# A change to a kernel

A Trainium2 kernel in raw Bass. Each change is traced through the code before it is run; then its result is given, and at the end why.

## The inputs

The reference program's inputs, by name, type and shape:

~~~text
x: float32 [1250, 1024]
src: int32 [40000]
dst: int32 [40000]
L0_gnn_W1: float32 [1024, 1500]
L0_gnn_b1: float32 [1500]
L0_gnn_W2: float32 [1500, 1024]
L0_gnn_b2: float32 [1024]
L0_ffn_W: float32 [1024, 1024]
L0_ffn_Wp: float32 [256, 1024]
L0_ffn_bp: float32 [256]
L0_ffn_sim: float32 [256, 4]
L0_ffn_temp: float32 [1]
L0_ffn_Wd0: float32 [1, 1024]
L0_ffn_Wu0: float32 [1024, 1]
L0_ffn_Wd1: float32 [2, 1024]
L0_ffn_Wu1: float32 [1024, 2]
L0_ffn_Wd2: float32 [4, 1024]
L0_ffn_Wu2: float32 [1024, 4]
L0_ffn_Wd3: float32 [8, 1024]
L0_ffn_Wu3: float32 [1024, 8]
~~~

## The kernel

This version passes the check below. Parts that the changes do not touch are left out, as marked.

~~~python
from contextlib import ExitStack
from math import sqrt
import numpy as np
import concourse.bass as bass
from concourse import mybir
ALU = mybir.AluOpType
ACT = mybir.ActivationFunctionType
F32 = mybir.dt.float32
F16 = mybir.dt.float16
I32 = mybir.dt.int32
AX_X = mybir.AxisListType.X
P = 128
N = 1250
D = 1024
MID = 1500
E = 40000
PROJ = 256
RANKS = (1, 2, 4, 8)
NEXP = len(RANKS)
R = sum(RANKS)
PD = PROJ + R
CLAMP_MAX = float(np.log(1.0 / 0.01))
NT = -(-N // P)
FT = D // P
MT = -(-MID // P)
W = 32
NWIN = NT * P // W
WPT = P // W
KEYS = NT * W
NCH = -(-E // P)
CG = -(-NCH // P)
CROWS = CG * P
DSPLIT = [(0, 417), (417, 417), (834, 416)]
MIDP = MT * P
HALF = MIDP // 2
GP = 96
X_SCALE = 1024.0
T1_SCALE = 8.0
KG = 4
KRING = 16
SRING = 32
SLOTS = MT + 1
def rows(t, n):
    return min(P, n - t * P)
def window_slots():
    out = []
    for w in range(NWIN):
        u0, u1 = (min(1.0, sqrt(v * W / N)) for v in (w, w + 1))
        p = u1 - u0
        out.append(int(E * p + 5 * sqrt(E * p * (1 - p)) + P - 2) // P + 1)
    return out
WSLOTS = window_slots()
WFIRST = [sum(WSLOTS[:w]) for w in range(NWIN + 1)]
NSLOT = WFIRST[NWIN]
assert NSLOT <= 512
NG = -(-NSLOT // KG)
NBLK = -(-NSLOT // P)
REST_WINS = [w for w in range(NWIN) if P * WSLOTS[w] + 1 > 2048]
REST_TILES = 1 + max(REST_WINS) // WPT
assert REST_WINS == list(range(WPT * REST_TILES))
FSLOT = 24
NF = -(-NSLOT // FSLOT)
AHEAD = 5
def feature_pieces(i):
    out, c, end = [], i * FSLOT, min((i + 1) * FSLOT, NSLOT)
    while c < end:
        n = min(end - c, P - c % P)
        out.append((c // P, c % P, n, (c - i * FSLOT) * P))
        c += n
    return out
def by_group(pairs):
    out = {NG: []}
    for group, item in pairs:
        out.setdefault(min(group, NG), []).append(item)
    return out
def tile_ends(tiles, later):
    return [(WFIRST[WPT * g + WPT + (g < REST_TILES)] // KG + later, g) for g in tiles]
ACT_STATS = 6
STATS_AT = by_group((2 + 6 * t, t) for t in range(ACT_STATS))
BN_AT = by_group((6 + 8 * (t - ACT_STATS), t) for t in range(ACT_STATS, NT))
STATS_END = 36
POOL_LO = 7
BATCHES = ((0, 2), (2, 4), (4, 6), (6, 8), (8, 9), (9, 10))
DEG_AT = by_group(tile_ends(range(NT), 3))
OUT_AT = by_group(tile_ends(range(NT), 4))
VAL_AT, HI_AT = (by_group((max(STATS_END + 8, group) + 2 * (g - b0), g) for b0, b1 in BATCHES for g in range(b0, b1)
                          for group, _ in tile_ends([b1 - 1], later)) for later in (11, 10))
SQ_A = 6
SQ_GROUPS = [44 + 8 * i for i in range(SQ_A)]
SQ_AT = by_group((group, i) for i, group in enumerate(SQ_GROUPS))
LOAD_AT = {}
for i, group in enumerate(SQ_GROUPS):
    LOAD_AT.setdefault(min(NF - 1, group // (FSLOT // KG) + 2), []).append(i + 2)
SQ1_AT = {0: range(SQ_A, SQ_A + 3), 1: range(SQ_A + 3, SQ_A + 7), 2: range(SQ_A + 7, 2 * FT)}
W1_AT = {f: range(*v) for f, v in {3: (0, 2), 4: (2, 5), 5: (5, 9), 6: (9, 12), 7: (12, 16)}.items()}
W2_AT = {7: (0, 1, 2), 8: (3, 4, 5), 9: (6, 7, 8), 10: (9, 10), 11: (11,)}
def build(nc, x, src_rows, dst_rows, ranges, line, member, W1, b1, W2, b2, WT, WpdT, bp, simT, temp, WuT, out):
    with ExitStack() as ctx:
        def sb(name, shape, dt):
            return ctx.enter_context(nc.sbuf_tensor(name, shape, dt))
        def sem(name):
            return ctx.enter_context(nc.semaphore(name))
# ... lines 103 to 107 left out
            def __init__(self, arena, size):
                self.arena, self.at, self.size = arena, 0, size
            def take(self, n, dt=F16):
                words = n * (2 if dt != F16 else 1)
                v = self.arena[:, self.at:self.at + words]
                self.at += words
                assert self.at <= self.size, (self.at, self.size)
                return v if dt == F16 else v.bitcast(dt)
# ... lines 116 to 180 left out
        ones = sb("ones", [P, P], F32)
# ... lines 182 to 189 left out
        flag_i = sb("flag_i", [1, 2], I32)
        cols = sb("cols", [P, 176], F32)
        used_cols = [0]
        def col(n):
            used_cols[0] += n
            assert used_cols[0] <= 176
            return cols[:, used_cols[0] - n:used_cols[0]]
        cmin, cmax, bcol, badc = col(CG), col(CG), col(2), col(2)
        xsum, xss, nmean, rstd = col(NT), col(NT), col(NT), col(NT)
        isd, xscale, xbias = col(NT), col(NT), col(NT)
        degv, ntmp, minus_half = col(NT), col(5), col(NT)
        eps_c, bigc, temp_c, tempe = col(1), col(2), col(1), col(1)
        b1c, b1s = col(MT), col(MT)
        small = sb("small", [P, 320], F32)
        used_small = [0]
        def sm(n):
            used_small[0] += n
            assert used_small[0] <= 320
            return small[:, used_small[0] - n:used_small[0]]
# ... lines 209 to 214 left out
        stats, mv, lnr = sm(12), sm(2), sm(4)
        W1_, B1_, T1_, W2_, H_, PD_, WW_, WU_ = range(8)
        Z_, G_ = B1_, T1_
        C_H, C_P, C_B, C_L = range(4)
# ... lines 219 to 222 left out
        bank = [ctx.enter_context(nc.psum_tensor(f"bank{i}", [P, 512], F32)) for i in range(8)]
        rest_dram = nc.dram_tensor("adj_rest_dram", (P, NT * NT * P), F16, kind="Internal").ap()
        S = {}
        class Sems:
            def __getitem__(self, name):
                if name not in S:
                    S[name] = sem(name)
                return S[name]
        S_ = Sems()
# ... lines 232 to 236 left out
        class Link:
            def __init__(self, eng, s):
                self.eng, self.s, self.n = eng, S_[s], 0
            def __call__(self, ins):
                self.n += 1
                ins.then_inc(self.s, 1)
                self.eng.wait_ge(self.s, self.n)
        loads = [("sq", "W1", k, h * HALF, HALF) for k in range(FT) for h in range(2)]
        loads += [("split", "W1", k, h * HALF, HALF) for k in range(FT) for h in range(2)]
# ... lines 246 to 254 left out
        for kind, *_ in loads:
            squares.append(squares[-1] + (kind == "sq"))
        def stage_freed(eng, i):
            if loads[i][0] == "sq":
                eng.wait_ge(S_["stage_sq"], squares[i + 1])
            else:
                eng.wait_ge(S_["stage_lo"], i + 1 - squares[i + 1])
        def places(a, k, c0):
            if a == "W1":
                v = arena3[:, :].rearrange("p (s h k n) -> p s h k n", s=SLOTS, h=2, k=FT)
                q = slice(1 + c0 // P, 1 + (c0 + HALF) // P)
                return v[:, q, 0, k, :], v[:, q, 1, k, :], W1_
            if a == "W2":
                return w2_slot[k][:, 0, :], w2_slot[k][:, 1, :], W2_
            if a == "Wpd":
                return wpd_hi[:, k, :], wpd_lo[:, k, :], PD_
            return w_hi[:, k, :], w_lo[:, k, :], WW_
        NCONST = 12
        block = ctx.enter_context(nc.Block())
        @block.sync
        def _(sp):
            sp.dma_start(dst_i[:], dst_rows.rearrange("(j p) e -> p j e", p=P)).then_inc(S_["edges_in"], 16)
            sp.dma_start(src_i[:], src_rows.rearrange("(j p) e -> p j e", p=P)).then_inc(S_["edges_in"], 16)
            sp.dma_start(rng_sb[0:NWIN, :], ranges).then_inc(S_["ranges_in"], 16)
# ... lines 279 to 283 left out
            def load(i):
                kind, a, k, c0, n = loads[i]
                if i >= 2:
                    stage_freed(sp, i - 2)
                m = rows(k, nrows[a])
                sp.dma_start(stage[0:m, i % 2, 0:n], dram[a][k * P:k * P + m, c0:c0 + n])\
                    .then_inc(stage_in[i % 2], 16)
# ... lines 291 to 318 left out
        def _(gp):
# ... lines 320 to 326 left out
            for o, pattern, base, mult in ((win_edge[:], [[W, 2]], 0, W), (chunk_row[:], [[P, CG]], 0, 1),
                                           (chunk_up, [[1, CROWS]], 1, 0), (chunk_down, [[-1, CROWS]], CROWS, 0),
                                           (iota16[:], [[1, KEYS]], 0, 0), (win_key[:], [[KEYS, NWIN]], 0, 0)):
                gp.iota(o, pattern, base=base, channel_multiplier=mult,
                        allow_small_or_imprecise_dtypes=True).then_inc(S_["consts"], 1)
            for o, v in ((zero16[:], 0.0), (ones16[:], 1.0), (ones[:], 1.0)):
                gp.memset(o, v).then_inc(S_["consts"], 1)
            gp.wait_ge(S_["cleared"], 6)
            gp.dma_start(b1c, b1).then_inc(S_["b1_in"], 16)
            gp.memset(feat_rows, 1.0).then_inc(S_["feat_ones"], 1)
            gp.wait_ge(S_["feat_ones"], 1)
            def source_lo(g):
                m = rows(g, N)
                gp.wait_ge(S_["xhi_made"], g + 1)
                gp.tensor_tensor(xs_lo[0:m, g, :], x_raw[0:m, g, :], xs_hi[0:m, g, :], ALU.subtract)\
                    .then_inc(S_["xlo_made"], 1)
            glink = Link(gp, "link_g")
            def invert_root(square, out, tmp):
                glink(gp.tensor_tensor(out, square, minus_half[:, 0:square.shape[1]], ALU.pow))
                glink(gp.tensor_tensor(tmp, out, out, ALU.mult))
                glink(gp.tensor_tensor(tmp, tmp, square, ALU.mult))
                glink(gp.tensor_scalar(tmp, tmp, -0.5, 1.5, ALU.mult, ALU.add))
                glink(gp.tensor_tensor(out, out, tmp, ALU.mult))
            def invert_std():
                gp.wait_ge(S_["x_ss"], ACT_STATS)
                gp.wait_ge(S_["bn_made"], NT - ACT_STATS)
                glink(gp.tensor_scalar(xss, xss, 1.0 / D, 1e-5, ALU.mult, ALU.add))
                invert_root(xss, rstd, xsum)
            def factors(b):
                c = slice(*BATCHES[b])
                gp.wait_ge(S_["degree_out"], c.stop)
                glink(gp.tensor_scalar(degv[:, c], degv[:, c], 1.0, None, ALU.max))
                invert_root(degv[:, c], isd[:, c], ntmp[:, 0:c.stop - c.start])
                glink(gp.tensor_tensor(xscale[:, c], isd[:, c], rstd[:, c], ALU.mult))
                glink(gp.tensor_scalar(xscale[:, c], xscale[:, c], X_SCALE, None, ALU.mult))
                gp.tensor_tensor(xbias[:, c], xscale[:, c], nmean[:, c], ALU.mult).then_inc(S_["factors_made"], 1)
            def sources():
                invert_std()
                lo = 0
                for b, (first, _) in enumerate(BATCHES):
                    factors(b)
                    while lo < min(first - 1, POOL_LO):
                        source_lo(lo)
                        lo += 1
                for g in range(lo, POOL_LO):
                    source_lo(g)
            rest_f32 = adj_rest.rearrange("p t d -> p (t d)").bitcast(F32)
            gp.memset(rest_f32, 0.0).then_inc(S_["rest_zero"], 1)
            gp.wait_ge(S_["flag_set"], 1)
            bad = gp.value_load(flag_i[0:1, 0:1], min_val=0, max_val=2 * NWIN)
            with gp.If(bad == 0):
                sources()
                gp.wait_ge(S_["rest_made"], len(REST_WINS))
            with gp.Else():
                gp.wait_ge(S_["rest_made"], NWIN)
# ... lines 382 to 390 left out
            for t in range(NT):
                m = rows(t, N)
                gp.wait_ge(xr_in[t], 16)
                gp.tensor_tensor(x2[0:m, t, :], x2[0:m, t, :], row_bc[0:m, 0:D], ALU.add).then_inc(S_["x2_b"], 1)
            gp.wait_ge(S_["x2_b"], NT)
            gp.dma_start(sim_bc[:], simT.partition_broadcast(P)).then_inc(S_["sim_in"], 16)
# ... lines 397 to 411 left out
        def _(dve):
            V = nc.vector
            link = Link(dve, "link_v")
            for o, v in ((cols[:], 0.0), (small[:], 0.0), (gate[:], 0.0), (start16, 1.0)):
                V.memset(o, v).then_inc(S_["cleared"], 1)
            dve.wait_ge(S_["cleared"], 4)
            V.memset(eps_c, 1e-5).then_inc(S_["cleared"], 1)
            V.memset(minus_half, -0.5).then_inc(S_["cleared"], 1)
            dve.wait_ge(S_["edges_in"], 32)
            V.tensor_reduce(cmin, dst_i, AX_X, ALU.min)
# ... lines 422 to 441 left out
            dve.wait_ge(S_["flag_sum"], 1)
            V.tensor_copy(flag_i[0:1, 0:1], bank[7][0:1, 0:1]).then_inc(S_["flag_set"], 1)
            dve.wait_ge(S_["sources_cut"], 1)
            V.tensor_scalar(src_low, sq_i, 15, None, ALU.bitwise_and).then_inc(S_["sources_cut"], 1)
# ... lines 446 to 453 left out
            V.tensor_scalar(up_i, src_i, P.bit_length() - 1, None, ALU.logical_shift_right)
            link(V.tensor_scalar(dst_i, dst_i, W - 1, None, ALU.bitwise_and))
            V.scalar_tensor_tensor(keys[:, 0], up_i, float(W), dst_i, ALU.mult, ALU.add).then_inc(S_["keys_ready"], 1)
            dve.wait_ge(S_["flag_set"], 1)
            def x_val(g):
                m = rows(g, N)
                dve.wait_ge(S_["factors_made"], 1 + [g < b1 for _, b1 in BATCHES].index(True))
                V.tensor_scalar(x_raw[0:m, g, :], x_raw[0:m, g, :], xscale[0:m, g:g + 1], xbias[0:m, g:g + 1],
                                ALU.mult, ALU.add).then_inc(S_["xval_made"], 1)
            def invert_root(root, square, out, tmp, link):
                link(V.reciprocal(out, root))
                link(V.tensor_tensor(tmp, out, out, ALU.mult))
                link(V.tensor_tensor(tmp, tmp, square, ALU.mult))
                link(V.tensor_scalar(tmp, tmp, -0.5, 1.5, ALU.mult, ALU.add))
                link(V.tensor_tensor(out, out, tmp, ALU.mult))
            def source_lo(g):
                m = rows(g, N)
                dve.wait_ge(S_["xhi_made"], g + 1)
                V.tensor_tensor(xs_lo[0:m, g, :], x_raw[0:m, g, :], xs_hi[0:m, g, :], ALU.subtract)\
                    .then_inc(S_["xlo_made_v"], 1)
            def x_stats(t, link):
                m = rows(t, N)
                dve.wait_ge(x_in[t], 16)
                for j in range(2):
                    ins = V.bn_stats(stats[0:m, 6 * j:6 * j + 6], x_raw[0:m, t, j * 512:(j + 1) * 512])
                link(ins)
                link(V.bn_aggr(mv[0:m, :], stats[0:m, :].rearrange("p (a b) -> p a b", a=2)))
                V.tensor_scalar(nmean[0:m, t:t + 1], mv[0:m, 0:1], -1.0, None, ALU.mult)
                V.tensor_scalar(xss[0:m, t:t + 1], mv[0:m, 1:2], float(D), None, ALU.mult).then_inc(S_["bn_made"], 1)
            def short_path():
                link = Link(dve, "link_fast")
                dve.wait_ge(S_["turned"], 1)
                V.tensor_copy(key_col[:, 0:NSLOT], bank[4][:, 0:NSLOT]).then_inc(S_["turned_used"], 1)
                dve.wait_ge(S_["turned_used"], 1)
                for w in range(NWIN):
                    for n in range(WFIRST[w], WFIRST[w + 1]):
                        if n % KG == 0:
                            for t in BN_AT.get(n // KG, ()):
                                x_stats(t, link)
                            for g in VAL_AT.get(n // KG, ()):
                                x_val(g)
                        if n % KG == 0 and n >= KRING:
                            dve.wait_ge(S_["key_used"], (n - KRING) // KG + 1)
                        ins = V.tensor_scalar(key_hot[:, n % KRING, :], iota16[:], float(KEYS * w),
                                              key_col[:, n:n + 1], ALU.add, ALU.is_equal)
                        if n % KG == KG - 1 or n == NSLOT - 1:
                            ins.then_inc(S_["key_made"], 1)
                for g in VAL_AT[NG]:
                    x_val(g)
                for g in range(POOL_LO, NT):
                    source_lo(g)
            def long_path():
                link = Link(dve, "link_slow")
                for i, c in enumerate((key_col, src_col)):
                    dve.wait_ge(S_["turned"], i + 1)
                    V.tensor_copy(c[:, 0:CROWS], bank[4 + i][:, 0:CROWS]).then_inc(S_["turned_used"], 1)
                dve.wait_ge(S_["turned_used"], 2)
                with dve.Fori(0, NWIN) as w:
                    with dve.Fori(0, NCH) as c:
                        dve.wait_ge(S_["slow_used"], w * NCH + c + 1)
                        V.tensor_scalar(src_hot[:, 0, :], iota16[:, 0:P], src_col[:, bass.ds(c, 1)], None, ALU.is_equal)
                        V.tensor_scalar(key_hot[:, 0, :], iota16[:], win_key[:, bass.ds(w, 1)],
                                        key_col[:, bass.ds(c, 1)], ALU.add, ALU.is_equal)\
                            .then_inc(S_["slow_made"], 1)
                for t in range(ACT_STATS, NT):
                    x_stats(t, link)
                for g in range(NT):
                    x_val(g)
                for g in range(POOL_LO, NT):
                    source_lo(g)
            bad = dve.value_load(flag_i[0:1, 0:1], min_val=0, max_val=2 * NWIN)
            with dve.If(bad == 0):
                short_path()
            with dve.Else():
                long_path()
            link(V.tensor_scalar(xss, degv, 2048.0, None, ALU.is_gt))
            V.tensor_reduce(bigc[:, 0:1], xss, AX_X, ALU.max).then_inc(S_["big_col"], 1)
            for j in range(3):
                if j == 2:
                    dve.wait_ge(S_["bcast_made"], 1)
                for i in range(4 * j, min(4 * j + 4, NT)):
                    ins = V.tensor_scalar(val[:, j % 2, (i % 4) * P:(i % 4 + 1) * P], ident[:], isd[:, i:i + 1],
                                          None, ALU.mult)
                ins.then_inc(S_["diag_made"], 1)
                if j == 0:
                    dve.wait_ge(S_["big_sum"], 1)
                    V.tensor_copy(flag_i[0:1, 1:2], bank[6][0:1, 0:1]).then_inc(S_["big_set"], 1)
            def pow2(cs, link):
                link(V.tensor_scalar(bound[:, cs], bound[:, cs], 1e-30, None, ALU.max))
                link(V.tensor_scalar(ipw.bitcast(I32)[:, cs], bound.bitcast(I32)[:, cs], 0x7F800000, None,
                                     ALU.bitwise_and))
                link(V.tensor_scalar(pw.bitcast(I32)[:, cs], ipw.bitcast(I32)[:, cs], -1.0, float(268 << 23),
                                     ALU.mult, ALU.add))
                link(V.tensor_scalar(ipw.bitcast(I32)[:, cs], ipw.bitcast(I32)[:, cs], float(-(14 << 23)), None,
                                     ALU.add))
            def split_lo(i):
                kind, a, k, c0, n = loads[i]
                m = rows(k, nrows[a])
                dve.wait_ge(S_["stage_hi"], i + 1 - squares[i + 1])
                hi, lo, p = places(a, k, c0)
                src = stage[0:m, i % 2, 0:n]
                if a == "W1":
                    src = src.rearrange("p (s n) -> p s n", n=P)
                V.scalar_tensor_tensor(lo[0:m], src, pw[0:m, p:p + 1], hi[0:m], ALU.mult, ALU.subtract)\
                    .then_inc(S_["stage_lo"], 1)
            def norms_ready(n):
                dve.wait_ge(S_["norm_done"], n)
            def t1_val(i):
                f, (n0, n) = i // 3, DSPLIT[i % 3]
                if i % 3 == 0:
                    dve.wait_ge(S_["t1_mm"], f + 1)
                if i == 0:
                    dve.wait_ge(S_["bcast_used"], 3)
                if i >= 2:
                    dve.wait_ge(S_["t1_lo"], i - 1)
                V.tensor_tensor(val[:, i % 2, 0:n], bank[3 * (f % 2) + i % 3][:, 0:n], row_bc[:, n0:n0 + n], ALU.mult)\
                    .then_inc(S_["t1_val"], 1)
            def t1_lo(i):
                f, (n0, n) = i // 3, DSPLIT[i % 3]
                dve.wait_ge(S_["t1_hi"], i + 1)
                V.tensor_tensor(t1T[1][:, f, n0:n0 + n], val[:, i % 2, 0:n], t1T[0][:, f, n0:n0 + n], ALU.subtract)\
                    .then_inc(S_["t1_lo"], 1)
# ... lines 576 to 619 left out
            link(V.tensor_tensor(coef[:, 6:7], coef[:, 6:7], pw[:, zc], ALU.mult))
            V.tensor_scalar(zcoef, isd, coef[:, 6:7], None, ALU.mult).then_inc(S_["z_coef"], 1)
            link(V.tensor_scalar(ocoef, isd, ipw[:, zc], None, ALU.mult))
            for t in range(NT):
# ... lines 624 to 637 left out
            def x2_tile(t):
# ... lines 639 to 647 left out
                dve.wait_ge(S_["x2_done"], t + 1)
                for j in range(2):
                    ins = V.bn_stats(stats[0:m, 6 * j:6 * j + 6], x2[0:m, t, j * 512:(j + 1) * 512])
                link(ins)
                V.bn_aggr(mv[0:m, :], stats[0:m, :].rearrange("p (a b) -> p a b", a=2)).then_inc(S_["ln_var"], 1)
                dve.wait_ge(S_["ln_std"], t + 1)
                link(V.tensor_scalar(mv[0:m, 1:2], mv[0:m, 1:2], 1e-5, None, ALU.add))
                invert_root(lnr[0:m, 0:1], mv[0:m, 1:2], lnr[0:m, 1:2], ntmp[0:m, 0:1], link)
                link(V.tensor_scalar(lnr[0:m, 2:3], lnr[0:m, 1:2], X_SCALE, None, ALU.mult))
                V.scalar_tensor_tensor(lnr[0:m, 3:4], mv[0:m, 0:1], -1.0, lnr[0:m, 2:3], ALU.mult, ALU.mult)\
                    .then_inc(S_["ln_coef"], 1)
            def yT_lo_tile(t):
                m = rows(t, N)
                for j in range(2):
                    dve.wait_ge(S_["yt_hi"], 2 * t + j + 1)
                    V.tensor_tensor(yT_lo[:, 4 * j:4 * j + 4, t * P:t * P + m],
                                    bank[6 + j][:, :].rearrange("p (k d) -> p k d", k=4)[:, :, 0:m],
                                    yT_hi[:, 4 * j:4 * j + 4, t * P:t * P + m], ALU.subtract)\
                        .then_inc(S_["yt_lo"], 1)
# ... lines 667 to 683 left out
            def sim_products(t):
                m = rows(t, N)
                dve.wait_ge(S_["p_val"], t + 1)
                for e in range(NEXP):
                    V.tensor_tensor_reduce(out=scratch[0:m, :], in0=pr[0:m, t, :], in1=sim_bc[0:m, e, :],
                                           scale=1.0, scalar=0.0, op0=ALU.mult, op1=ALU.add,
                                           accum_out=dots[0:m, t, e:e + 1]).then_inc(S_["dots_made"], 1)
                    dve.wait_ge(S_["dots_made"], NEXP * t + e + 1)
# ... lines 692 to 694 left out
            for t in range(NT):
# ... lines 696 to 701 left out
                V.scalar_tensor_tensor(pr[0:m, t, :], b[0:m, 0:PROJ], coef[0:m, C_P:C_P + 1], bp_bc[0:m, :],
                                       ALU.mult, ALU.add).then_inc(S_["p_val"], 1)
                V.tensor_scalar(down[0:m, t, :], b[0:m, PROJ:PD], coef[0:m, C_P:C_P + 1], None, ALU.mult)\
                    .then_inc(S_["p_used"], 1)
# ... lines 706 to 711 left out
            def each(v):
                return v.unsqueeze(2).to_broadcast([P, NT, NEXP])
# ... lines 714 to 754 left out
            for t in range(NT):
# ... lines 756 to 760 left out
                for j in range(2):
                    V.scalar_tensor_tensor(res[t % 2][0:m, j * 512:(j + 1) * 512], bank[q + j][0:m, :],
                                           coef[0:m, C_B:C_B + 1], x2[0:m, t, j * 512:(j + 1) * 512],
                                           ALU.mult, ALU.add).then_inc(S_["res_half"], 1)
                dve.wait_ge(S_["res_half"], 2 * t + 2)
                dve.wait_ge(S_["l_mm"], t + 1)
# ... lines 767 to 772 left out
        def _(act):
            A = nc.scalar.activation
            link = Link(act, "link_a")
            last_note = [None]
            def note_free():
                if last_note[0]:
                    act.wait_ge(S_[last_note[0][0]], last_note[0][1])
            def noted(name, value):
                last_note[0] = (name, value)
            def x_stats(t, link):
                m = rows(t, N)
                act.wait_ge(x_in[t], 16)
                if t == 0:
                    act.wait_ge(S_["cleared"], 6)
                note_free()
                link(A(junk[0:m, :], x_raw[0:m, t, :], ACT.Copy, accum_out=xsum[0:m, t:t + 1]))
                link(A(nmean[0:m, t:t + 1], xsum[0:m, t:t + 1], ACT.Copy, scale=-1.0 / D))
                A(junk[0:m, :], x_raw[0:m, t, :], ACT.Square, bias=nmean[0:m, t:t + 1],
                  accum_out=xss[0:m, t:t + 1]).then_inc(S_["x_ss"], 1)
                noted("x_ss", t + 1)
            def square(i):
                kind, a, k, c0, n = loads[i]
                m = rows(k, nrows[a])
                ss = {"W1": w1_ss, "W2": w2_ss, "W": w_ss, "Wpd": wpd_ss}[a]
                q = 2 * k + c0 // HALF if a == "W1" else k
                act.wait_ge(stage_in[i % 2], 16 * (i // 2 + 1))
                note_free()
                A(junk[0:m, 0:n], stage[0:m, i % 2, 0:n], ACT.Square, accum_out=ss[0:m, q:q + 1])\
                    .then_inc(S_["stage_sq"], 1)
                noted("stage_sq", squares[i + 1])
            def add_up(q, v):
                note_free()
                last_note[0] = None
                return A(junk[:, 0:v.shape[1]], v, ACT.Copy, accum_out=sums[:, q:q + 1])
            def norm(n, q0, q1):
                act.wait_ge(S_["norm_sum"], n)
                A(norms[:, q0:q1], bank[7][:, 0:q1 - q0], ACT.Sqrt).then_inc(S_["norm_done"], 1)
            def split_hi(i):
                kind, a, k, c0, n = loads[i]
                m = rows(k, nrows[a])
                act.wait_ge(stage_in[i % 2], 16 * (i // 2 + 1))
                hi, lo, p = places(a, k, c0)
                src = stage[0:m, i % 2, 0:n]
                if a == "W1":
                    src = src.rearrange("p (s n) -> p s n", n=P)
                A(hi[0:m], src, ACT.Copy, scale=pw[0:m, p:p + 1]).then_inc(S_["stage_hi"], 1)
            def degree_out(g):
                act.wait_ge(S_["deg_done"], g + 1)
                A(degv[:, g:g + 1], bank[7][:, g:g + 1], ACT.Copy).then_inc(S_["degree_out"], 1)
            def source_hi(g):
                m = rows(g, N)
                act.wait_ge(S_["xval_made"], g + 1)
                A(xs_hi[0:m, g, :], x_raw[0:m, g, :], ACT.Copy).then_inc(S_["xhi_made"], 1)
            def take(w, j=None):
                act.wait_ge(S_["win_done"], w + 1)
                b = bank[w % WPT if j is None else j]
                A(adj[:, :, bass.ds(w * W, W)], b[:, 0:KEYS].rearrange("p (t d) -> p t d", t=NT), ACT.Copy)\
                    .then_inc(S_["adj_made"], 1)
            def take_rest(w, j=None):
                act.wait_ge(S_["sub_done"], w + 1)
                b = bank[w % WPT if j is None else j]
                A(adj_rest[:, :, bass.ds(w * W, W)], b[:, 0:KEYS].rearrange("p (t d) -> p t d", t=NT), ACT.Copy)\
                    .then_inc(S_["rest_made"], 1)
            act.wait_ge(S_["sources_cut"], 1)
            A(feat[:, :, 2, :], low_i, ACT.Copy).then_inc(S_["feat_made"], 1)
            act.wait_ge(S_["sources_cut"], 2)
            A(feat[:, :, 1, :], src_low, ACT.Copy).then_inc(S_["feat_made"], 1)
            act.wait_ge(S_["dst_cut"], 1)
            A(keys[:, 1], win_i, ACT.Copy, scale=float(KEYS)).then_inc(S_["keys_ready"], 1)
            act.wait_ge(S_["flag_set"], 1)
# ... lines 843 to 845 left out
                def source_hots(g):
                    n = min(KG, NSLOT - KG * g)
                    if g * KG >= SRING:
                        act.wait_ge(S_["key_used"], g - SRING // KG + 1)
                    act.wait_ge(S_["score_made"], g + 1)
                    q = KG * g % SRING
                    A(src_hot[:, q:q + n, :].rearrange("p s n -> p (s n)"), bank[5 + g % 2][:, 0:n * P], ACT.Relu)\
                        .then_inc(S_["src_made"], 1)
# ... lines 854 to 1001 left out
            def yT_hi_tile(t):
                m = rows(t, N)
                for j in range(2):
                    act.wait_ge(S_["yt_mm"], 2 * t + j + 1)
                    A(yT_hi[:, 4 * j:4 * j + 4, t * P:t * P + m],
                      bank[6 + j][:, :].rearrange("p (k d) -> p k d", k=4)[:, :, 0:m], ACT.Copy)\
                        .then_inc(S_["yt_hi"], 1)
            npd = [i for i, l in enumerate(loads) if l[0] == "split" and l[1] == "Wpd"]
            for t in range(NT):
                m = rows(t, N)
                act.wait_ge(S_["ln_var"], t + 1)
                A(lnr[0:m, 0:1], mv[0:m, 1:2], ACT.Sqrt, bias=eps_c[0:m, :]).then_inc(S_["ln_std"], 1)
                act.wait_ge(S_["ln_coef"], t + 1)
                if t == 0:
# ... lines 1016 to 1018 left out
                A(val[0:m, :, :].rearrange("p a b -> p (a b)"), x2[0:m, t, :], ACT.Identity, bias=lnr[0:m, 3:4],
                  scale=lnr[0:m, 2:3]).then_inc(S_["y_made"], 1)
                if t >= 1:
                    yT_hi_tile(t - 1)
# ... lines 1023 to 1025 left out
                if t == 4:
# ... lines 1027 to 1030 left out
                    last_note[0] = None
                    A(simr, simss, ACT.Sqrt).then_inc(S_["sim_norm"], 1)
            yT_hi_tile(NT - 1)
            nw = [i for i, l in enumerate(loads) if l[0] == "split" and l[1] == "W"]
# ... lines 1035 to 1051 left out
            act.wait_ge(S_["p_sq"], NT)
            A(pnorm, pss, ACT.Sqrt).then_inc(S_["p_norm"], 1)
            A(tempe, tempv, ACT.Exp).then_inc(S_["temp_exp"], 1)
            act.wait_ge(S_["exp_in"], 1)
# ... lines 1056 to 1058 left out
        def _(pe):
            T = nc.tensor
# ... lines 1061 to 1069 left out
            T.matmul(bank[4][:, 0:NSLOT], start16[0:NWIN + 1, 0:1].to_broadcast([NWIN + 1, P]),
                     member_sb[0:NWIN + 1, :], start=True, stop=True).then_inc(S_["slot_rows"], 1)
            pe.wait_ge(S_["range_cols"], 1)
            T.matmul(bank[7][0:1, 0:1], badc[0:NWIN, 0:1], ones[0:NWIN, 0:1], start=True, stop=True)\
                .then_inc(S_["flag_sum"], 1)
            def close_window(j, t):
                T.matmul(bank[j][:, bass.ds(t * W, W)], ident16[:], ident16[:, j * W:(j + 1) * W],
                         start=False, stop=True, skip_group_check=True).then_inc(S_["win_done"], 1)
            def open_window(j):
                T.matmul(bank[j][:, 0:W], ident16[:], zero16[:], start=True, stop=False, skip_group_check=True)
            def subtract(w, j):
                pe.wait_ge(S_["adj_made"], w + 1)
                T.matmul(bank[j][:, 0:KEYS], minus16[:], adj[:, :, bass.ds(w * W, W)], start=False, stop=True,
                         skip_group_check=True).then_inc(S_["sub_done"], 1)
            def degrees(g, parts):
                if len(parts) == 2:
                    pe.wait_ge(S_["rest_made"], WPT * (g + 1))
                else:
                    pe.wait_ge(S_["adj_made"], WPT * (g + 1))
                if g:
                    pe.wait_ge(S_["degree_out"], g)
                for i, a in enumerate(parts):
                    for t in range(NT):
                        ins = T.matmul(bank[7][:, g:g + 1], a[:, t, g * P:(g + 1) * P], ones16[:, 0:1],
                                       start=(i == 0 and t == 0), stop=(i == len(parts) - 1 and t == NT - 1))
                ins.then_inc(S_["deg_done"], 1)
            pe.wait_ge(S_["flag_set"], 1)
            bad = pe.value_load(flag_i[0:1, 0:1], min_val=0, max_val=2 * NWIN)
            with pe.If(bad == 0):
                def gather_features(b):
                    m = rows(b, NSLOT)
                    for j in range(CG):
                        ins = T.matmul(bank[b][0:m, 0:3 * P], pick_slot[:, j, b * P:b * P + m],
                                       feat[:, j].rearrange("p k e -> p (k e)"), start=(j == 0), stop=(j == CG - 1))
                    ins.then_inc(S_["feat_mm"], 1)
# ... lines 1105 to 1157 left out
                pe.wait_ge(S_["adj_made"], NWIN)
                pe.wait_ge(S_["rest_made"], len(REST_WINS))
            with pe.Else():
                pe.wait_ge(S_["feat_made"], 3)
# ... lines 1162 to 1170 left out
                def slow_windows(g):
                    for j in range(WPT):
                        w = WPT * g + j
                        open_window(j)
                        with pe.Fori(0, NCH) as c:
                            pe.wait_ge(S_["slow_made"], w * NCH + c + 1)
                            T.matmul(bank[j][:, 0:KEYS], src_hot[:, 0, :], key_hot[:, 0, :], start=False, stop=True,
                                     skip_group_check=True).then_inc(S_["slow_used"], 1)
                        close_window(j, g)
                        subtract(w, j)
# ... lines 1181 to 1187 left out
            def norm_mm(n, q0, q1):
                pe.wait_ge(S_["norm_in"], n)
                if n == 1:
                    pe.wait_ge(S_["bcast_used"], 3)
                else:
                    pe.wait_ge(S_["norm_done"], n - 1)
                T.matmul(bank[7][:, 0:q1 - q0], ones[:], sums[:, q0:q1], start=True, stop=True)\
                    .then_inc(S_["norm_sum"], 1)
            def t1_group(f, t, last=False):
                m = rows(t, N)
                for p, xp in enumerate((xs_hi, xs_lo)):
                    for j, (n0, n) in enumerate(DSPLIT):
                        ins = T.matmul(bank[3 * (f % 2) + j][:, 0:n], xp[0:m, t, f * P:(f + 1) * P],
                                       adj[0:m, t, n0:n0 + n], start=(t == 0 and p == 0), stop=(last and p == 1),
                                       skip_group_check=True)
                return ins
            def t1_rest(f):
                with pe.If(big > 0):
                    for t in range(NT):
                        m = rows(t, N)
                        for xp in (xs_hi, xs_lo):
                            for j, (n0, n) in enumerate(DSPLIT):
                                T.matmul(bank[3 * (f % 2) + j][:, 0:n], xp[0:m, t, f * P:(f + 1) * P],
                                         adj_rest[0:m, t, n0:n0 + n], start=False, stop=False, skip_group_check=True)
            big = None
            for f in range(FT):
                if f >= 2:
                    pe.wait_ge(S_["t1_val"], 3 * (f - 1))
                for t in range(NT):
                    if f == 0:
                        if t < POOL_LO:
                            pe.wait_ge(S_["xlo_made"], t + 1)
                        else:
                            pe.wait_ge(S_["xlo_made_v"], t + 1 - POOL_LO)
                    if t == NT - 1:
                        if f == 0:
                            pe.wait_ge(S_["big_col"], 1)
                            T.matmul(bank[6][0:1, 0:1], bigc[:, 0:1], ones[:, 0:1], start=True, stop=True)\
                                .then_inc(S_["big_sum"], 1)
                            pe.wait_ge(S_["big_set"], 1)
                            big = pe.value_load(flag_i[0:1, 1:2], min_val=0, max_val=P)
                        t1_rest(f)
                    ins = t1_group(f, t, t == NT - 1)
                ins.then_inc(S_["t1_mm"], 1)
                if f == 0:
# ... lines 1233 to 1263 left out
            for t in range(NT):
# ... lines 1265 to 1269 left out
                for k in range(MT):
                    K = rows(k, MID)
# ... lines 1272 to 1297 left out
            def conv2(t, s, a, first, last):
                m, K = rows(t, N), rows(s, N)
                for p in range(2):
                    for j in range(2):
                        ins = T.matmul(bank[2 * ((t + 1) % 3) + j][0:m, :], a[0:K, s, t * P:t * P + m],
                                       z[p][0:K, s, j * 512:(j + 1) * 512], start=(first and p == 0),
                                       stop=(last and p == 1), skip_group_check=True)
                return ins
# ... lines 1306 to 1322 left out
            def project(t):
                m = rows(t, N)
                b = bank[(t + 4) % 6]
                pe.wait_ge(S_["x2_done"], min(NT, 8 + t // 2))
                if t >= 6:
                    pe.wait_ge(S_["p_used"], t - 5)
                pe.wait_ge(S_["yt_lo"], 2 * t + 2)
                for k in range(FT):
                    for q, (yp, wp) in enumerate(((yT_hi, wpd_hi), (yT_hi, wpd_lo), (yT_lo, wpd_hi))):
                        ins = T.matmul(b[0:m, 0:PD], yp[:, k, t * P:t * P + m], wp[:, k, :],
                                       start=(k == 0 and q == 0), stop=(k == FT - 1 and q == 2))
                ins.then_inc(S_["p_mm"], 1)
# ... lines 1335 to 1355 left out
            def low_rank(t):
                m = rows(t, N)
                q0 = 4 * ((t + 1) % 2)
                if t >= 2:
                    pe.wait_ge(S_["res_made"], t - 1)
                for j in range(2):
                    ins = T.matmul(bank[q0 + 2 + j][0:m, :], gT[0:GP, t, 0:m], wu[0:GP, j * 512:(j + 1) * 512],
                                   start=True, stop=True)
                ins.then_inc(S_["l_mm"], 1)
# ... lines 1365 to 1381 left out
def square_line():
    l = np.arange(P)
    out = np.zeros((P, P), np.float16)
    out[0], out[1], out[2], out[3], out[4] = -1, -1, 2 * l, -(l * l // 16 * 16), 1 - l * l % 16
    return out
def slot_members():
    out = np.zeros((NWIN + 1, NSLOT), np.float16)
    for w in range(NWIN):
        out[w, WFIRST[w]:WFIRST[w + 1]] = 1
        out[NWIN, WFIRST[w]:WFIRST[w + 1]] = np.arange(WSLOTS[w])
    return out
def kernel(**inputs):
# ... lines 1394 to 1399 left out
    b1 = np.zeros(MIDP, np.float32)
# ... lines 1401 to 1416 left out
    args = [nc.dram_tensor("in_" + k, v.shape, mybir.dt.from_np(v.dtype), kind="ExternalInput").ap()
            for k, v in arrays.items()]
    o = nc.dram_tensor("out", (N, D), F32, kind="ExternalOutput").ap()
# ... lines 1420 to 1423 left out
~~~

## The check

Each version is built for the chip and then run in the instruction-level simulator with its race detector on. The run must end, and the outputs must be finite and agree with the reference within bounds. A version can fail by a data race, a semaphore race, a deadlock, NaN or inf, wrong values, a read of memory that it has not written, or a refusal by the build. The simulator fills memory that was never written with NaN and refuses most reads of bytes that still belong to an earlier tile. The race detector takes semaphore waits and drains, with what follows from them, as order. Queue order serves between TensorE's matmuls and transposes, except in the row-tile case below; on another engine it does not order a compute instruction's write after an earlier compute instruction's read, whatever the distance. It also counts as data races, when nothing orders them, two engines on one PSUM bank and 32-partition quadrant, reads included; two matmuls from different row tiles of one tiling mode into one bank and quadrant; and two Pool instructions in which different Q7 cores both read or both write the same 16 partitions, the cores being counted from each operand's start partition. A wait on an engine's compute instruction covers its earlier compute instructions. Most reads of SBUF or PSUM bytes last written under another tensor's name are refused, padding included.

## Change 1, to the kernel above

~~~diff
--- before.py
+++ after.py
@@ -80,11 +80,13 @@
 BN_AT = by_group((6 + 8 * (t - ACT_STATS), t) for t in range(ACT_STATS, NT))
 STATS_END = 36
 POOL_LO = 7
-BATCHES = ((0, 2), (2, 4), (4, 6), (6, 8), (8, 9), (9, 10))
+BATCHES = ((0, 2), (2, 4), (4, 6), (6, 8))
+LAST = 8
 DEG_AT = by_group(tile_ends(range(NT), 3))
 OUT_AT = by_group(tile_ends(range(NT), 4))
 VAL_AT, HI_AT = (by_group((max(STATS_END + 8, group) + 2 * (g - b0), g) for b0, b1 in BATCHES for g in range(b0, b1)
                           for group, _ in tile_ends([b1 - 1], later)) for later in (11, 10))
+HI_AT[NG] += range(LAST, NT)
 SQ_A = 6
 SQ_GROUPS = [44 + 8 * i for i in range(SQ_A)]
 SQ_AT = by_group((group, i) for i, group in enumerate(SQ_GROUPS))
@@ -197,7 +199,7 @@
         cmin, cmax, bcol, badc = col(CG), col(CG), col(2), col(2)
         xsum, xss, nmean, rstd = col(NT), col(NT), col(NT), col(NT)
         isd, xscale, xbias = col(NT), col(NT), col(NT)
-        degv, ntmp, minus_half = col(NT), col(5), col(NT)
+        degv, ntmp, minus_half, last_root, warm = col(NT), col(5), col(NT), col(NT - LAST), col(1)
         eps_c, bigc, temp_c, tempe = col(1), col(2), col(1), col(1)
         b1c, b1s = col(MT), col(MT)
         small = sb("small", [P, 320], F32)
@@ -269,6 +271,24 @@
             if a == "Wpd":
                 return wpd_hi[:, k, :], wpd_lo[:, k, :], PD_
             return w_hi[:, k, :], w_lo[:, k, :], WW_
+        def invert_root(eng, link, square, out, tmp, root=None):
+            if root is None:
+                link(eng.tensor_tensor(out, square, minus_half[:, 0:square.shape[1]], ALU.pow))
+            else:
+                link(eng.reciprocal(out, root))
+            link(eng.tensor_tensor(tmp, out, out, ALU.mult))
+            link(eng.tensor_tensor(tmp, tmp, square, ALU.mult))
+            link(eng.tensor_scalar(tmp, tmp, -0.5, 1.5, ALU.mult, ALU.add))
+            link(eng.tensor_tensor(out, out, tmp, ALU.mult))
+        def factors(eng, link, g0, g1, root=None):
+            c, tmp = slice(g0, g1), ntmp[:, 2 * (g0 >= LAST):2 * (g0 >= LAST) + g1 - g0]
+            if root is not None:
+                eng.tensor_scalar(root, root, 1.0, None, ALU.max)
+            link(eng.tensor_scalar(degv[:, c], degv[:, c], 1.0, None, ALU.max))
+            invert_root(eng, link, degv[:, c], isd[:, c], tmp, root)
+            link(eng.tensor_tensor(xscale[:, c], isd[:, c], rstd[:, c], ALU.mult))
+            link(eng.tensor_scalar(xscale[:, c], xscale[:, c], X_SCALE, None, ALU.mult))
+            return eng.tensor_tensor(xbias[:, c], xscale[:, c], nmean[:, c], ALU.mult)
         NCONST = 12
         block = ctx.enter_context(nc.Block())
         @block.sync
@@ -341,30 +361,17 @@
                 gp.tensor_tensor(xs_lo[0:m, g, :], x_raw[0:m, g, :], xs_hi[0:m, g, :], ALU.subtract)\
                     .then_inc(S_["xlo_made"], 1)
             glink = Link(gp, "link_g")
-            def invert_root(square, out, tmp):
-                glink(gp.tensor_tensor(out, square, minus_half[:, 0:square.shape[1]], ALU.pow))
-                glink(gp.tensor_tensor(tmp, out, out, ALU.mult))
-                glink(gp.tensor_tensor(tmp, tmp, square, ALU.mult))
-                glink(gp.tensor_scalar(tmp, tmp, -0.5, 1.5, ALU.mult, ALU.add))
-                glink(gp.tensor_tensor(out, out, tmp, ALU.mult))
             def invert_std():
                 gp.wait_ge(S_["x_ss"], ACT_STATS)
                 gp.wait_ge(S_["bn_made"], NT - ACT_STATS)
                 glink(gp.tensor_scalar(xss, xss, 1.0 / D, 1e-5, ALU.mult, ALU.add))
-                invert_root(xss, rstd, xsum)
-            def factors(b):
-                c = slice(*BATCHES[b])
-                gp.wait_ge(S_["degree_out"], c.stop)
-                glink(gp.tensor_scalar(degv[:, c], degv[:, c], 1.0, None, ALU.max))
-                invert_root(degv[:, c], isd[:, c], ntmp[:, 0:c.stop - c.start])
-                glink(gp.tensor_tensor(xscale[:, c], isd[:, c], rstd[:, c], ALU.mult))
-                glink(gp.tensor_scalar(xscale[:, c], xscale[:, c], X_SCALE, None, ALU.mult))
-                gp.tensor_tensor(xbias[:, c], xscale[:, c], nmean[:, c], ALU.mult).then_inc(S_["factors_made"], 1)
+                invert_root(gp, glink, xss, rstd, xsum)
             def sources():
                 invert_std()
                 lo = 0
                 for b, (first, _) in enumerate(BATCHES):
-                    factors(b)
+                    gp.wait_ge(S_["degree_out"], BATCHES[b][1])
+                    factors(gp, glink, *BATCHES[b]).then_inc(S_["factors_made"], 1)
                     while lo < min(first - 1, POOL_LO):
                         source_lo(lo)
                         lo += 1
@@ -457,15 +464,10 @@
             dve.wait_ge(S_["flag_set"], 1)
             def x_val(g):
                 m = rows(g, N)
-                dve.wait_ge(S_["factors_made"], 1 + [g < b1 for _, b1 in BATCHES].index(True))
+                if g < LAST:
+                    dve.wait_ge(S_["factors_made"], 1 + [g < b1 for _, b1 in BATCHES].index(True))
                 V.tensor_scalar(x_raw[0:m, g, :], x_raw[0:m, g, :], xscale[0:m, g:g + 1], xbias[0:m, g:g + 1],
                                 ALU.mult, ALU.add).then_inc(S_["xval_made"], 1)
-            def invert_root(root, square, out, tmp, link):
-                link(V.reciprocal(out, root))
-                link(V.tensor_tensor(tmp, out, out, ALU.mult))
-                link(V.tensor_tensor(tmp, tmp, square, ALU.mult))
-                link(V.tensor_scalar(tmp, tmp, -0.5, 1.5, ALU.mult, ALU.add))
-                link(V.tensor_tensor(out, out, tmp, ALU.mult))
             def source_lo(g):
                 m = rows(g, N)
                 dve.wait_ge(S_["xhi_made"], g + 1)
@@ -500,8 +502,6 @@
                             ins.then_inc(S_["key_made"], 1)
                 for g in VAL_AT[NG]:
                     x_val(g)
-                for g in range(POOL_LO, NT):
-                    source_lo(g)
             def long_path():
                 link = Link(dve, "link_slow")
                 for i, c in enumerate((key_col, src_col)):
@@ -517,17 +517,25 @@
                             .then_inc(S_["slow_made"], 1)
                 for t in range(ACT_STATS, NT):
                     x_stats(t, link)
-                for g in range(NT):
+                for g in range(LAST):
                     x_val(g)
-                for g in range(POOL_LO, NT):
-                    source_lo(g)
             bad = dve.value_load(flag_i[0:1, 0:1], min_val=0, max_val=2 * NWIN)
             with dve.If(bad == 0):
                 short_path()
             with dve.Else():
                 long_path()
+            dve.wait_ge(S_["degree_out"], NT)
+            dve.wait_ge(S_["factors_made"], len(BATCHES))
+            link(factors(V, link, LAST, NT, last_root))
             link(V.tensor_scalar(xss, degv, 2048.0, None, ALU.is_gt))
             V.tensor_reduce(bigc[:, 0:1], xss, AX_X, ALU.max).then_inc(S_["big_col"], 1)
+            for g in range(LAST, NT):
+                x_val(g)
+            for g in range(POOL_LO, NT):
+                source_lo(g)
+                if g == POOL_LO:
+                    dve.wait_ge(S_["big_sum"], 1)
+                    V.tensor_copy(flag_i[0:1, 1:2], bank[6][0:1, 0:1]).then_inc(S_["big_set"], 1)
             for j in range(3):
                 if j == 2:
                     dve.wait_ge(S_["bcast_made"], 1)
@@ -535,9 +543,6 @@
                     ins = V.tensor_scalar(val[:, j % 2, (i % 4) * P:(i % 4 + 1) * P], ident[:], isd[:, i:i + 1],
                                           None, ALU.mult)
                 ins.then_inc(S_["diag_made"], 1)
-                if j == 0:
-                    dve.wait_ge(S_["big_sum"], 1)
-                    V.tensor_copy(flag_i[0:1, 1:2], bank[6][0:1, 0:1]).then_inc(S_["big_set"], 1)
             def pow2(cs, link):
                 link(V.tensor_scalar(bound[:, cs], bound[:, cs], 1e-30, None, ALU.max))
                 link(V.tensor_scalar(ipw.bitcast(I32)[:, cs], bound.bitcast(I32)[:, cs], 0x7F800000, None,
@@ -651,8 +656,13 @@
                 link(ins)
                 V.bn_aggr(mv[0:m, :], stats[0:m, :].rearrange("p (a b) -> p a b", a=2)).then_inc(S_["ln_var"], 1)
                 dve.wait_ge(S_["ln_std"], t + 1)
+                link(V.reciprocal(lnr[0:m, 1:2], lnr[0:m, 0:1]))
                 link(V.tensor_scalar(mv[0:m, 1:2], mv[0:m, 1:2], 1e-5, None, ALU.add))
-                invert_root(lnr[0:m, 0:1], mv[0:m, 1:2], lnr[0:m, 1:2], ntmp[0:m, 0:1], link)
+                tmp, inv = ntmp[0:m, 0:1], lnr[0:m, 1:2]
+                link(V.tensor_tensor(tmp, inv, inv, ALU.mult))
+                link(V.tensor_tensor(tmp, tmp, mv[0:m, 1:2], ALU.mult))
+                link(V.tensor_scalar(tmp, tmp, -0.5, 1.5, ALU.mult, ALU.add))
+                link(V.tensor_tensor(inv, inv, tmp, ALU.mult))
                 link(V.tensor_scalar(lnr[0:m, 2:3], lnr[0:m, 1:2], X_SCALE, None, ALU.mult))
                 V.scalar_tensor_tensor(lnr[0:m, 3:4], mv[0:m, 0:1], -1.0, lnr[0:m, 2:3], ALU.mult, ALU.mult)\
                     .then_inc(S_["ln_coef"], 1)
@@ -818,6 +828,8 @@
                 A(hi[0:m], src, ACT.Copy, scale=pw[0:m, p:p + 1]).then_inc(S_["stage_hi"], 1)
             def degree_out(g):
                 act.wait_ge(S_["deg_done"], g + 1)
+                if g >= LAST:
+                    A(last_root[:, g - LAST:g - LAST + 1], bank[7][:, g:g + 1], ACT.Sqrt)
                 A(degv[:, g:g + 1], bank[7][:, g:g + 1], ACT.Copy).then_inc(S_["degree_out"], 1)
             def source_hi(g):
                 m = rows(g, N)
@@ -833,6 +845,8 @@
                 b = bank[w % WPT if j is None else j]
                 A(adj_rest[:, :, bass.ds(w * W, W)], b[:, 0:KEYS].rearrange("p (t d) -> p t d", t=NT), ACT.Copy)\
                     .then_inc(S_["rest_made"], 1)
+            act.wait_ge(S_["cleared"], 6)
+            A(warm, eps_c, ACT.Sqrt)
             act.wait_ge(S_["sources_cut"], 1)
             A(feat[:, :, 2, :], low_i, ACT.Copy).then_inc(S_["feat_made"], 1)
             act.wait_ge(S_["sources_cut"], 2)
@@ -1219,11 +1233,12 @@
                             pe.wait_ge(S_["xlo_made"], t + 1)
                         else:
                             pe.wait_ge(S_["xlo_made_v"], t + 1 - POOL_LO)
+                    if f == 0 and t == 5:
+                        pe.wait_ge(S_["big_col"], 1)
+                        T.matmul(bank[6][0:1, 0:1], bigc[:, 0:1], ones[:, 0:1], start=True, stop=True)\
+                            .then_inc(S_["big_sum"], 1)
                     if t == NT - 1:
                         if f == 0:
-                            pe.wait_ge(S_["big_col"], 1)
-                            T.matmul(bank[6][0:1, 0:1], bigc[:, 0:1], ones[:, 0:1], start=True, stop=True)\
-                                .then_inc(S_["big_sum"], 1)
                             pe.wait_ge(S_["big_set"], 1)
                             big = pe.value_load(flag_i[0:1, 1:2], min_val=0, max_val=P)
                         t1_rest(f)
~~~

### Trace

1. The hunks in order.
 - Constants: `BATCHES` loses `(8, 9)` and `(9, 10)`, `LAST = 8` arrives, and `HI_AT[NG]` gains 8 and 9.
 - `cols`: `last_root` (2 columns) and `warm` (1 column) are added.
 - Shared `invert_root` and `factors` move to the outer level, with engine and link as arguments.
 - Pool: local versions go; `sources` waits on `degree_out` and increments `factors_made` four times.
 - DVE: `x_val` waits on `factors_made` only for g < 8. `source_lo` 7 to 9 and `x_val` 8 and 9 move behind the If. DVE computes the factors of tiles 8 and 9. The `big_sum` wait and flag copy move between `source_lo(7)` and `source_lo(8)`.
 - `x2_tile`: the Newton step is written inline.
 - ACT: a Sqrt of `bank[7]` into `last_root` for g >= 8, and a `warm` Sqrt early on.
 - PE: the `bank[6]` matmul moves from t = 9 to t = 5 of f = 0.

2. Schedule tables. From `window_slots`, windows 36 to 39 take 7, 6, 6, 2 slots and windows 32 to 35 take 7 each. `NSLOT` is roughly 419, so `NG` is about 105. Tile 7 ends near group 92, tile 8 near 99. With `later` = 10, the old `HI_AT` put 8 (99 + 10) and 9 at `NG`. The new line puts them there too. Entries of tiles 0 to 7 depend only on their own batch and keep their groups. `VAL_AT[NG]` exists because `by_group` creates it, so `for g in VAL_AT[NG]` is sound.

3. Can ACT block in `source_hi(8)` before it runs `degree_out(9)`, which DVE now needs before `x_val(8)`? `OUT_AT` places `degree_out(9)` at `NG`. The old `source_hi(9)` from the same `HI_AT[NG]` list needed `factors_made` 6, hence `degree_out` 10. A loop over that list therefore had to follow `degree_out(9)`; the list is [8, 9] before and after. The loops themselves are left out (scores part), but this inference gives no cycle. In the long path ACT's loop is left out too. Printed DVE code reaches any `x_val` only after all NWIN windows, and nothing printed puts `degree_out(9)` after `source_hi(8)`.

4. Pool trips. b = 0: waits `degree_out` 2, factors 0:2. b = 1: waits 4, factors 2:4, then `source_lo(0)`. b = 2: `source_lo` 1, 2. b = 3: waits 8, factors 6:8, then 3, 4. The tail loop does 5 and 6. `factors_made` ends at 4, and DVE waits `len(BATCHES)` = 4. `x_val(7)` uses index 3, so it waits for 4. Only Pool increments this semaphore, so no other increment can meet the wait. The removed Pool waits for `degree_out` 9 and 10 might have shielded lines 382 to 390, which are left out; no printed access rests on them.

5. DVE factors of tiles 8, 9. `dve.wait_ge(S_["degree_out"], NT)` needs 10. ACT writes `last_root` before the Copy that increments, and a wait on an engine's compute instruction covers its earlier compute instructions, so both `last_root` columns and `degv[:, 8:10]` are ready. The max on `root` carries no link. Does `reciprocal(out, root)` then read it stale? The Trainium skill's Vector engine page warns that DRAIN does not protect a same-engine read-after-write. Here the next instruction, the max on `degv`, is linked and waited for, and that wait covers the earlier max. Closed.

6. Other operands of that call. `rstd` is Pool's and was finished before `factors_made` 4. `nmean[:, 8:10]` was written by DVE in `x_stats` without a link. The chain is `bn_made` 4, Pool's wait in `invert_std`, then `factors_made`, then DVE, so it is ordered. Partitions 98 to 127 of column 9 hold the zeros of the `cols` memset. `ntmp` is 2:4 on DVE against 0:2 on Pool, within 5 columns. `degv`, `isd`, `xscale` and `xbias` are disjoint by column.

7. After the call, `link(factors(...))` waits for the `xbias` write, so `x_val(8)` reads finished scale and bias though its wait is gone. The tensor_scalar into `xss` reads all of `degv`: columns 0:8 from Pool (covered by 4), 8:10 by links. Pool's reads of `xss` in `invert_std` are before `factors_made`. `x_raw` tiles 8 and 9 were read by `bn_stats`, whose last instruction is linked, so the write is ordered behind the reads.

8. `source_lo` on DVE. `x_val(g)` increments `xval_made`, ACT's `source_hi(g)` waits g + 1, DVE waits `xhi_made` g + 1. For g = 7: `xval_made` 8 came from the path before. For 8 and 9: counts 9 and 10 were issued just before the loop. No deadlock within this pair.

9. The `big` handshake. PE at f = 0, t = 5 has passed `xlo_made` 6, which is Pool's alone. It waits `big_col` 1, issued by DVE before `x_val(8)`. PE then writes `bank[6][0:1, 0:1]`. DVE, after `source_lo(7)`, waits `big_sum` and increments `big_set`. PE t = 7 needs `xlo_made_v` 1, already issued; t = 8 needs 2 and t = 9 needs 3, both issued after the flag copy, whose `big_sum` came at t = 5. Then `big_set` is met. No cycle.

10. Could ACT still be reading bank 6 from `source_hots` (banks 5 and 6) when the earlier matmul writes it? The old position had `xhi_made` 10 behind it; the new one does not. `big_col` follows DVE's wait for `degree_out` 10, and `degrees(9)` waits `adj_made` 40. ACT's last take depends on the last window, which needs the last source hots. ACT's bank 6 reads are therefore behind `degree_out(9)`. Between t = 5 and `big_set`, PE writes banks 0 to 2 only, so DVE's read of bank 6 meets no PE write. The open groups in 0 to 2 are untouched by a `start=True` in bank 6, since the Trainium skill's PSUM page limits the clear to the bank written.

11. ACT additions. The Sqrt and Copy both read `bank[7][:, g:g+1]` on one engine after `deg_done` g + 1. PE's next `degrees` waits `degree_out` g, which covers the Sqrt. `warm` is written after `cleared` 6, and `eps_c` was set by the fifth increment; `warm` has no reader. Sqrt from PSUM to SBUF F32 is the form `norm` uses.

12. Values. Degree 0 gives root 0, raised to 1, with `degv` raised to 1, so the reciprocal is 1 and Newton keeps 1. Otherwise one Newton step with `degv` as the square corrects the Sqrt table's error. `reciprocal` is a VectorE operation and only DVE passes `root`.

13. Column space. Printed `col` calls sum to 10 + 40 + 30 + 25 + 5 + 24 = 134, and 137 with the new three, against 176. Lines 209 to 214 and 219 to 222 are left out and follow the `sm` helper; the total cannot be closed fully, but 39 columns remain.

14. `x2_tile` inline: `reciprocal` reads `lnr` column 0 after `ln_std`, then `mv` gains 1e-5 after ACT has read it, then the same three Newton steps, each linked. `ntmp` column 0 is long released by Pool. Other callers of the old signature, if any, lie in lines left out; none is printed.

15. `diag_made` keeps its order: `val` buffer 0 is rewritten at j = 2 only after `bcast_made` 1. Removing the flag copy from j = 0 takes only `big_sum` away, now waited for earlier.

16. Weighing: no fault follows from the printed lines. The riskiest new access is the PE write to bank 6 at t = 5, closed by `pe.wait_ge(S_["big_col"], 1)` behind DVE's `degree_out` wait for NT. Remaining doubt lies in the omitted Pool and ACT lines. The forecast is that the version passes.

Verdict before the run: it passes the check (chance of passing: 86 in 100).

### Result

The version passed the check.

## Why change 1 passed

A near version deadlocked:

~~~text
DeadlockException: Deadlock detected!
simulate(): machine quiescent with 36 timeline(s) still parked — deadlock:
  core 0 I-1437: parked on SemWait { wait: SyncWait { sync_type: semaphore, id: 147, ant_name: Some("xhi_made"), wait_mode: sem_ge_imm, wait_value: Some(9), wait_reg: None }, receive_overhead_ns: 7 }
  core 0 I-205: parked on SemWait { wait: SyncWait { sync_type: semaphore, id: 134, ant_name: Some("stage_sq"), wait_mode: sem_ge_imm, wait_value: Some(7), wait_reg: None }, receive_overhead_ns: 0 }
[cut]
~~~

From that version to this one:

~~~diff
--- before.py
+++ after.py
@@ -87,4 +87,5 @@
 VAL_AT, HI_AT = (by_group((max(STATS_END + 8, group) + 2 * (g - b0), g) for b0, b1 in BATCHES for g in range(b0, b1)
                           for group, _ in tile_ends([b1 - 1], later)) for later in (11, 10))
+HI_AT[NG] += range(LAST, NT)
 SQ_A = 6
 SQ_GROUPS = [44 + 8 * i for i in range(SQ_A)]
~~~

Shortening `BATCHES` to end at tile 8 also shortens the comprehension that builds `HI_AT`, since it iterates `for g in range(b0, b1)`. Tiles 8 and 9 would get no entry, although `for g in range(POOL_LO, NT)` still calls `source_lo(g)` for them on DVE. That function waits `xhi_made` for g + 1, and each increment comes from one `source_hi` on ACT. The line `HI_AT[NG] += range(LAST, NT)` restores both entries.

The near version lacks exactly this line. Its message shows a wait on `xhi_made` for 9. Among the printed waits, that is DVE's `source_lo(8)`, because Pool's calls stop at g = 6. Eight increments were supplied and nothing issued the ninth. The message does not name the engine. The wait on `stage_sq` for 7 fits SP's `stage_freed` for load 6, likely a follow-on: ACT does not get to its seventh square because PE cannot finish f = 0. The ACT loop that reads `HI_AT` is left out.

`VAL_AT` needs no such addition: `for g in range(LAST, NT)` calls `x_val(g)` directly, after DVE's own factors. The deciding rule comes from the code and the message: a semaphore wait needs issued increments that add up to its value.

On a chip. No chip run of this version is shown, and a pass in the simulator leaves that open.

The trace in hindsight. The forecast was right. Step 2 decided it: with `NSLOT` 418 (the trace's rough 419 is one too many) and `NG` 105, tile 8 ends at group 99, so the old table put tiles 8 and 9 at `NG`, and `HI_AT[NG] += range(LAST, NT)` does the same. The trace never said what its absence would do; step 8 counted the `xhi_made` pairs without tying them to that table. Step 14 miscounts: the inline code is one Newton step made of four linked instructions, not three steps. Nothing in the forecast rests on that count.

Step 3 rested on an inference about ACT's left-out loops, and the pass settles it for the branch that ran. Steps 4, 13 and 14 left doubts about unprinted Pool lines, column use and callers; the pass settles these for the build and the simulated path. Which branch the test's inputs take is not shown. Step 16 ranked the bank 6 write highest, while the near version broke at the table.

To carry over. When a range such as `BATCHES` is shortened to move work to another engine, list every table derived from it, and for each remaining wait count whether the calls those tables issue still supply enough increments.
